# A change to a kernel

A Trainium2 kernel in Tile for eight cores. Each change is traced through the code before it is run; then its result is given, and at the end why.

## The inputs

From the reference program:

~~~python
kernel_name = 'mk_cond_seq_d1_seqx_r2_ddeab8'
~~~

The reference program's inputs, by name, type and shape, before any split over the cores:

~~~text
x: bfloat16 [32, 128, 576]
cond_1152: bfloat16 [32, 576]
L0_cond_g1: bfloat16 [1]
L0_cond_g2: bfloat16 [1]
L0_cond_qkv_w: bfloat16 [1728, 576]
L0_cond_qkv_b: bfloat16 [1728]
L0_cond_qg: bfloat16 [1]
L0_cond_kg: bfloat16 [1]
L0_cond_proj_w: bfloat16 [576, 576]
L0_cond_proj_b: bfloat16 [576]
L0_cond_fc1_w: bfloat16 [2304, 576]
L0_cond_fc1_b: bfloat16 [2304]
L0_cond_fc2_w: bfloat16 [576, 2304]
L0_cond_fc2_b: bfloat16 [576]
L0_cond_ada_w: bfloat16 [3456, 576]
L0_cond_ada_b: bfloat16 [3456]
~~~

## The kernel

This version passes the check below. Parts that the changes do not touch are left out, as marked.

~~~python
from contextlib import ExitStack
from concourse import mybir
import concourse.bass as bass
BF = mybir.dt.bfloat16
F32 = mybir.dt.float32
AF = mybir.ActivationFunctionType
ALU = mybir.AluOpType
AX = mybir.AxisListType
ALL = ("core_a", "core_b", "hbm")
D = 576
NB = 4
KC = 5
HID = 2304
NU = 2 * NB
def input_shard_spec():
    return {
        "x": (ALL, None, None),
        "L0_cond_proj_w": (ALL, None),
        "L0_cond_proj_b": (ALL,),
        "L0_cond_fc1_w": (ALL, None),
        "L0_cond_fc2_w": (ALL, None),
        "L0_cond_ada_w": (ALL, None),
        "L0_cond_ada_b": (ALL,),
    }
def kp(k):
    return 128 if k < 4 else 64
def kb(k):
    return 128 if k < 4 else 65
class Plan:
    SEM = 0.13
    COLD = 20.0
    def __init__(self):
        self.ops = []
        self.free = {}
        self.done = {}
        self.wr = {}
        self.rd = {}
        self.n = 0
    def op(self, eng, dur, fn, r=(), w=(), prio=None, lat=None, delay=0.0):
        deps = set()
        i = self.n
        self.n += 1
        for k in r:
            if k in self.wr:
                deps.add(self.wr[k])
        for k in w:
            if k in self.wr:
                deps.add(self.wr[k])
            deps.update(self.rd.get(k, ()))
        deps.discard(i)
        for k in r:
            self.rd.setdefault(k, set()).add(i)
        for k in w:
            self.wr[k] = i
            self.rd[k] = set()
        self.ops.append((i, eng, dur, fn, deps, i if prio is None else prio, self.SEM if lat is None else lat, delay))
        return i
    def run(self):
        todo = {o[0]: o for o in self.ops}
        self.ops = []
        order = []
        while todo:
            best = None
            for i, eng, dur, fn, deps, prio, lat, delay in todo.values():
                if any(d in todo for d in deps):
                    continue
                ready = max([0.0] + [self.done[d] + delay for d in deps])
                t = max(self.free.get(eng, 0.0), ready)
                key = (t, ready if eng == "DMA" else prio)
                if best is None or key < best[0]:
                    best = (key, i)
            (t, _), i = best
            _, eng, dur, fn, deps, prio, lat, delay = todo.pop(i)
            if eng == "PE" and t < self.COLD:
                dur *= 1.9
            self.free[eng] = t + dur
            self.done[i] = t + dur + lat
            order.append((t, i, eng, dur, fn))
        order.sort(key=lambda o: (o[0], o[1]))
        for o in order:
            if o[4]:
                o[4]()
        return order
def kernel(tc, ins, outs):
    nc = tc.nc
    PE, ACT, DVE, POOL, SP = nc.tensor, nc.scalar, nc.vector, nc.gpsimd, nc.sync
    x = ins["x"]
    c_in = ins["cond_1152"]
    W = {k[8:]: v for k, v in ins.items() if k.startswith("L0_cond_")}
    out = outs[0]
    GRP = [list(range(8))]
# ... lines 92 to 94 left out
    op = pl.op
    def dma(dur, fn, r=(), w=(), eng="SP"):
        n = ("issued", pl.n)
        op(eng, {"SP": 0.57, "ACT": 0.67, "POOL": 0.53}[eng], fn, r=r, w=[n], lat=1.6 if eng == "POOL" else 0.7)
        op("DMA", dur, None, r=[n], w=w, lat=0.95)
    with (
        tc.sbuf_pool(name="cst", bufs=1) as cst,
        tc.psum_pool(name="ps", bufs=1) as ps,
        tc.tile_pool(name="dram", bufs=1, space=bass.MemoryType.DRAM) as dram,
        ExitStack() as es,
    ):
        su = es.enter_context(tc.sbuf_pool(name="su", bufs=1))
        QK = [ps.tile([128, 2, 512], F32, name=f"QK{i}") for i in range(2)]
        SS = ps.tile([128, 2, 512], F32, name="SS")
        PT = [ps.tile([128, 512], F32, name=f"PT{i}") for i in range(2)]
        QKb = [t[:].bitcast(BF) for t in QK]
        SSb = SS[:].bitcast(BF)
        PTb = [t[:].bitcast(BF) for t in PT]
        c_sb = su.tile([32, D], BF, name="c_sb")
        ada_n = su.tile([108, 4, D], BF, name="ada_n")
        qkv_n = su.tile([72, 3, D], BF, name="qkv_n")
        prj_n = su.tile([72, D], BF, name="prj_n")
        fc1_n = su.tile([96, 3, D], BF, name="fc1_n")
        fc2_n = su.tile([72, HID], BF, name="fc2_n")
        b1_n = su.tile([18, 128], BF, name="b1_n")
        adaT = su.tile([128, KC, 432], BF, name="adaT")
        qkvTa = su.tile([128, 3, 216], BF, name="qkvTa")
        qkvTb = su.tile([128, 2, 216], BF, name="qkvTb")
        prjT = su.tile([128, KC, 72], BF, name="prjT")
        fc1T = su.tile([128, KC, 288], BF, name="fc1T")
        fc2T = su.tile([128, 18, 72], BF, name="fc2T")
        th = su.tile([32, D], F32, name="th")
        sc = su.tile([32, D], BF, name="sc")
        scT = su.tile([128, KC, 32], BF, name="scT")
        mod_s = su.tile([32, 432], BF, name="mod_s")
        moda = su.tile([32, 8, 432], BF, name="moda")
        gt = su.tile([32, 2, D], BF, name="gt")
        sel4 = su.tile([32, NB], BF, name="sel4")
        xs = cst.tile([128, NB, D], BF, name="xs")
        b2bc = cst.tile([128, D], BF, name="b2bc")
        scl = cst.tile([128, 4], BF, name="scl")
        ident = cst.tile([128, 128], BF, name="ident")
        ones = cst.tile([128, 128], BF, name="ones")
        nhalf = cst.tile([128, 4], F32, name="nhalf")
        wqa = cst.tile([128, 8, 3, 216], BF, name="wqa")
        wqb = cst.tile([128, 8, 2, 216], BF, name="wqb")
        wp = cst.tile([128, 8, KC, 72], BF, name="wp")
        w1 = cst.tile([128, KC, 8, 288], BF, name="w1")
        w2 = cst.tile([128, 8, 18, 72], BF, name="w2")
        gd = dram.tile([32, 2, D], BF, name="gd")
        gbc = cst.tile([128, NB, 2, D], BF, name="gbc")
        b1T = cst.tile([128, 18], F32, name="b1T")
        modT = cst.tile([128, 4, KC, NB], F32, name="modT")
        ss1 = cst.tile([128, NB], F32, name="ss1")
        rs1 = cst.tile([128, NB], F32, name="rs1")
        scf = cst.tile([128, 4], F32, name="scf")
        cg = cst.tile([128, 3], F32, name="cg")
        hT = [cst.tile([128, KC, 128], BF, name=f"hT{b}") for b in range(NB)]
        oT = [cst.tile([128, KC, 128], BF, name=f"oT{b}") for b in range(2)]
        qn = [cst.tile([128, 2, 2, 4, 64], BF, name=f"qn{i}") for i in range(3)]
        vt = [cst.tile([128, 8, 37], BF, name=f"vt{i}") for i in range(5)]
        h2T = [cst.tile([128, KC, 256], BF, name=f"h2T{i}") for i in range(2)]
        x1 = [cst.tile([128, D], F32, name=f"x1_{b}") for b in range(NB)]
        ss2 = [cst.tile([128, 1], F32, name=f"ss2_{b}") for b in range(NB)]
        rs2 = [cst.tile([128, 2], F32, name=f"rs2_{b}") for b in range(NB)]
        xn = [cst.tile([128, D], BF, name=f"xn{i}") for i in range(2)]
        jk = [cst.tile([128, D], BF, name=f"jk{i}") for i in range(2)]
        sq = cst.tile([128, 2, 8, 36], BF, name="sq")
        ssq = [cst.tile([128, 2, 2, 4], F32, name=f"ssq{i}") for i in range(2)]
        rq = [cst.tile([128, 2, 2, 4], F32, name=f"rq{i}") for i in range(2)]
        qkT = [cst.tile([128, 2, 4, 128], BF, name=f"qkT{i}") for i in range(2)]
        nm = [cst.tile([128, 8], BF, name=f"nm{i}") for i in range(2)]
        dg = [cst.tile([128, 2, 4, 128], BF, name=f"dg{i}") for i in range(2)]
        pT = [cst.tile([128, 2, 4, 128], BF, name=f"pT{i}") for i in range(2)]
        osb = [cst.tile([128, 16, 36], BF, name=f"osb{i}") for i in range(2)]
        rc = [cst.tile([128, 8], F32, name=f"rc{i}") for i in range(2)]
        tm = [cst.tile([128, 288], F32, name=f"tm{i}") for i in range(2)]
        ptn = [0]
        def next_pt():
            ptn[0] += 1
            return ptn[0] % 2
# ... lines 176 to 202 left out
        )
        dma(1.77, lambda: SP.dma_start(out=xs[:], in_=x.rearrange("b p f -> p b f")), w=["xs"])
        for i, n in enumerate(("g1", "g2", "qg", "kg")):
            dma(
                0.06,
                lambda i=i, n=n: POOL.dma_start(out=scl[:, i : i + 1], in_=W[n].rearrange("(o f) -> o f", o=1).to_broadcast([128, 1])),
                r=["ident"],
                w=[f"scl{i}"],
                eng="POOL",
            )
        dma(1.0, lambda: SP.dma_start(out=fc1_n[:], in_=W["fc1_w"].rearrange("(a p) f -> p a f", p=96)), w=["fc1n"])
        dma(0.23, lambda: SP.dma_start(out=prj_n[:], in_=W["proj_w"][:, :]), w=["prjn"])
        dma(0.01, lambda: SP.dma_start(out=prjT[64:65, 4, :], in_=W["proj_b"].rearrange("(o f) -> o f", o=1)), w=["prjT4"])
        op("ACT", 0.58, lambda: ACT.activation(th[:], c_sb[:], AF.Tanh, scale=0.5), r=["c", "acttab"], w=["th"])
        op(
            "DVE",
            0.67,
            lambda: DVE.scalar_tensor_tensor(sc[:], th[:], 1.0, c_sb[:], op0=ALU.add, op1=ALU.mult),
            r=["th"],
            w=["sc"],
        )
        op("DVE", 0.07, lambda: DVE.tensor_copy(out=sel4[:], in_=ident[0:32, bass.ds(pid_v * NB, NB)]), r=["ident"], w=["sel4"])
        def scT_pe():
            for k in range(KC):
                PE.transpose(PTb[0][: kp(k), 32 * k : 32 * k + 32], sc[:, 128 * k : 128 * k + kp(k)], ident[0:32, 0:32])
        def scT_ev():
            DVE.tensor_scalar(scT[:, 0:4, :].rearrange("p k f -> p (k f)"), PTb[0][:, 0:128], 0.5, None, op0=ALU.mult)
            DVE.tensor_scalar(scT[0:64, 4, :], PTb[0][0:64, 128:160], 0.5, None, op0=ALU.mult)
        op("PE", 0.12, scT_pe, r=["sc", "ident"], w=["PT0"])
        op("DVE", 0.22, scT_ev, r=["PT0"], w=["scT"])
        def wT(dst, src, na, p, k, kd, pap, pkey, eng, dur, r, w):
            def pe():
                for a in range(na):
                    PE.transpose(pap[: kp(k), a * p : (a + 1) * p], src[:, a, 128 * k : 128 * k + kp(k)], ident[0:p, 0:p])
            def ev():
                f = DVE.tensor_copy if eng == "DVE" else ACT.copy
                f(out=dst[: kp(k), kd, :], in_=pap[: kp(k), 0 : na * p])
            op("PE", na * p / 2300.0, pe, r=[r, "ident"], w=[pkey])
            op(eng, dur, ev, r=[pkey], w=w)
        ada_ps = [(QKb[0][:, 0], "QK0a"), (QKb[0][:, 1], "QK0b"), (QKb[1][:, 0], "QK1a"), (QKb[1][:, 1], "QK1b")]
        ada_prio = pl.n + 3
        for k in range(KC):
            a, key = ada_ps[k % 4]
            wT(adaT, ada_n, 4, 108, k, k, a, key, "DVE", 0.29, "ada", [f"adaT{k}"])
        def qkvw_pe(ks, p):
            for i, k in enumerate(ks):
                for a in range(3):
                    c = 216 * i + 72 * a
                    PE.transpose(PTb[p][: kp(k), c : c + 72], qkv_n[:, a, 128 * k : 128 * k + kp(k)], ident[0:72, 0:72])
        def qkvb_ev():
            ACT.copy(out=qkvTb[:, 0, :], in_=PTb[0][:, 0:216])
            ACT.copy(out=qkvTb[0:64, 1, :], in_=PTb[0][0:64, 216:432])
        op("PE", 0.29, lambda: qkvw_pe((0, 1, 2), 1), r=["qkv", "ident"], w=["PT1"], prio=ada_prio + 0.5)
        op("ACT", 0.59, lambda: ACT.copy(out=qkvTa[:].rearrange("p k f -> p (k f)"), in_=PTb[1][:, 0:648]), r=["PT1"], w=["qkvTa"])
        with tc.collective(replica_groups=GRP, shared_outs=[t[:] for t in (wqa, wqb, wp, w1, w2, moda)], sems=6) as cc:
            S = cc.sems
            def gather(i, dur, dst, src, r, w, pat="R p f -> S p R f"):
                def go():
                    n = cc.remote_dma_broadcast_einops(dst, src, remote_sem=S[i], repeat=pat)
                    cc.wait_inc(S[i], n, acquire=[dst])
                op("POOL", 0.1, go, r=r, w=[("issued", i)], lat=0.6)
                op("DMA", dur, None, r=[("issued", i)], w=w, lat=0.4)
# ... lines 265 to 280 left out
            op("DVE", 0.52, lambda: DVE.tensor_copy(out=mod_s[:], in_=SS[0:32, 0, 0:432]), r=["SS"], w=["mod_s"])
            for b in range(NB):
                def sqx(b=b):
                    if b % 2 == 0:
                        DVE.scalar_tensor_tensor(
                            jk[0][:], xs[:, b, :], 1.0, xs[:, b, :], op0=ALU.mult, op1=ALU.mult, accum_out=ss1[:, b : b + 1]
                        )
                    else:
                        ACT.activation(jk[1][:], xs[:, b, :], AF.Square, accum_out=ss1[:, b : b + 1])
# ... lines 290 to 297 left out
            op("POOL", 1.0, lambda: POOL.tensor_tensor(rs1[:], ss1[:], nhalf[:], op=ALU.pow), r=["ss1", "nhalf"], w=["rs1p"])
# ... lines 299 to 309 left out
            def gains():
                DVE.tensor_copy(out=scf[:], in_=scl[:])
                DVE.tensor_scalar(cg[:, 0:2], scf[:, 0:2], 24.0, None, op0=ALU.mult)
                DVE.tensor_scalar(cg[:, 2:3], scf[:, 2:3], scf[:, 3:4], 6.0 * 2.0**24, op0=ALU.mult, op1=ALU.mult)
            op("DVE", 0.4, gains, r=[f"scl{i}" for i in range(4)] + ["ss1"], w=["cg"])
            op("DVE", 0.13, lambda: DVE.tensor_scalar(rs1[:], rs1[:], cg[:, 0:1], None, op0=ALU.mult), r=["rs1p", "cg"], w=["rs1"])
            for b in range(NB):
                op("POOL", 0.14, lambda b=b: POOL.memset(hT[b][64:65, 4, :], 1.0), w=[f"hT{b}"], prio=60)
            for b in range(2):
                op("POOL", 0.14, lambda b=b: POOL.memset(oT[b][64:65, 4, :], 1.0), w=[f"oT{b}"], prio=60)
            for i, t in enumerate(qn):
                op("POOL", 0.46, lambda t=t: POOL.memset(t[:, :, :, :, 32:64].rearrange("p a w h d -> p (a w h) d"), 0.0), w=[f"qn{i}"], prio=60)
            for i, t in enumerate(vt):
                op("POOL", 0.04, lambda t=t: POOL.memset(t[:, :, 36:37], 1.0), w=[f"vt{i}"], prio=60)
            for i, t in enumerate(h2T):
                op("POOL", 0.24, lambda t=t: POOL.memset(t[64:128, 4, :], 0.0), w=[f"h2T{2 * i}", f"h2T{2 * i + 1}"], prio=60)
            def prj_pe(p):
                for k in range(KC):
                    PE.transpose(PTb[p][: kp(k), 72 * k : 72 * k + 72], prj_n[:, 128 * k : 128 * k + kp(k)], ident[0:72, 0:72])
            def prj_ev(p):
                DVE.tensor_copy(out=prjT[:, 0:4, :].rearrange("p k f -> p (k f)"), in_=PTb[p][:, 0:288])
                DVE.tensor_copy(out=prjT[0:64, 4, :], in_=PTb[p][0:64, 288:360])
            p = next_pt()
            op("PE", 0.16, lambda p=p: prj_pe(p), r=["prjn", "ident", "mm"], w=[f"PT{p}"])
            op("DVE", 0.33, lambda p=p: prj_ev(p), r=[f"PT{p}"], w=["prjT"])
            gather(3, 2.05, wp[:].rearrange("p r k f -> p r (k f)"), prjT[:].rearrange("p k f -> p (k f)"), ["prjT", "prjT4", ("issued", 2)], ["wp"])
            for k in range(KC):
                p = next_pt()
                e = "ACT" if k % 2 else "DVE"
                wT(fc1T, fc1_n, 3, 96, k, k, PTb[p], f"PT{p}", e, 0.29 if k % 2 else 0.22, "fc1n", [f"fc1T{k}"])
            late = [("issued", 2)]
            dma(1.0, lambda: POOL.dma_start(out=fc2_n[:], in_=W["fc2_w"][:, :]), r=late, w=["fc2n"], eng="POOL")
            dma(0.03, lambda: POOL.dma_start(out=b1_n[:], in_=W["fc1_b"].rearrange("(t p) -> t p", p=128)), r=late, w=["b1n"], eng="POOL")
            dma(
                0.45,
                lambda: POOL.dma_start(out=b2bc[:], in_=W["fc2_b"].rearrange("(o f) -> o f", o=1).to_broadcast([128, D])),
                r=late,
                w=["b2bc"],
                eng="POOL",
            )
            def chunks(a):
                return lambda k: a[:, 128 * k : 128 * k + 128]
            xt = [
                lambda k: (QKb[0] if k < 3 else SSb)[:, 0, 128 * k : 128 * k + 128],
                chunks(QKb[1][:, 0]),
                chunks(QKb[1][:, 1]),
                chunks(SSb[:, 1]),
            ]
            xk = [["QK0a", "SS"], ["QK1a"], ["QK1b"], ["SSb"]]
            def tr5(t, i):
                for k in range(KC):
                    PE.transpose(t(k)[: kp(k)], xn[i][:, 128 * k : 128 * k + kp(k)], ident[:])
            def modulate(t, dst, ji, b, ks, eng):
                for k in ks:
                    p = kp(k)
                    sh, s1 = modT[:p, ji, k, b : b + 1], modT[:p, ji + 1, k, b : b + 1]
                    if eng == "DVE":
                        DVE.tensor_scalar(dst[:p, k, :], t(k)[:p], s1, sh, op0=ALU.mult, op1=ALU.add)
                    else:
                        ACT.activation(dst[:p, k, :], t(k)[:p], AF.Identity, bias=sh, scale=s1)
            def x_T(b):
                op(
                    "DVE",
                    0.28,
                    lambda: DVE.tensor_scalar(xn[b % 2][:], xs[:, b, :], rs1[:, b : b + 1], None, op0=ALU.mult),
                    r=["rs1", "xs"],
                    w=[f"xn{b % 2}"],
                )
                op("PE", 0.36, lambda: tr5(xt[b], b % 2), r=[f"xn{b % 2}", "ident"], w=xk[b])
            x_T(0)
            modf = moda[:].rearrange("p r f -> p (r f)")
            JS = (0, 1, 3, 4)
            MT = [PT[i][:, 0 : 2 * KC * NB].rearrange("p (j k b) -> p j k b", j=2, k=KC) for i in range(2)]
            def mod_pe(jj, p):
                for ji in (2 * jj, 2 * jj + 1):
                    for k in range(KC):
                        PE.matmul(
                            MT[p][: kp(k), ji % 2, k, :],
                            modf[:, D * JS[ji] + 128 * k : D * JS[ji] + 128 * k + kp(k)],
                            sel4[:],
                            start=True,
                            stop=True,
                        )
            def mod_ev(jj, p):
                for a, z, pp in ((0, 4, 128), (4, 5, 64)):
                    DVE.tensor_copy(out=modT[:pp, 2 * jj, a:z, :], in_=MT[p][:pp, 0, a:z, :])
                    DVE.tensor_scalar(modT[:pp, 2 * jj + 1, a:z, :], MT[p][:pp, 1, a:z, :], 1.0, None, op0=ALU.add)
            def mod_half(jj):
                p = next_pt()
                op("PE", 0.25, lambda: mod_pe(jj, p), r=["moda", "sel4"], w=[f"PT{p}"])
                op("DVE", 0.32, lambda: mod_ev(jj, p), r=[f"PT{p}"], w=[f"modT{jj}"])
# ... lines 401 to 414 left out
            op("DVE", 1.26, lambda: modulate(xt[2], hT[2], 0, 2, range(KC), "DVE"), r=["modT0", "QK1b"], w=["hT2", "hT2b"])
            op("ACT", 1.72, lambda: modulate(xt[3], hT[3], 0, 3, range(KC), "ACT"), r=["modT0", "SSb"], w=["hT3", "hT3b"])
            mod_half(1)
            dma(0.2, lambda: SP.dma_start(out=gd[:], in_=gt[:]), r=["gt"], w=["gd"])
            dma(
                3.4,
                lambda: SP.dma_start(
                    out=gbc[:].rearrange("p b w f -> p (b w f)"),
                    in_=gd[bass.ds(pid_s * NB, NB)].rearrange("b w f -> (b w f)").rearrange("(o f) -> o f", o=1).to_broadcast([128, NB * 2 * D]),
                ),
                r=["gd"],
                w=["gbc"],
            )
            landed = cst.tile([1, 2], BF, name="landed")
            op("POOL", 0.1, lambda: POOL.tensor_copy(out=landed[:], in_=gbc[0:1, 0, 0, 0:2]), r=["gbc"], w=["landed"])
            gather(4, 8.2, w1[:], fc1T[:], [f"fc1T{k}" for k in range(KC)] + ["landed"], ["w1"], "R p k f -> S p k R f")
            def qkv_mm(u, j):
                b, hf = divmod(u, 2)
                o = QK[u % 2][:, j, 0:432].rearrange("p (w r f) -> p r w f", w=3, r=2)
                for k in range(KC):
                    wsl = wqa[:, :, k, :] if k < 3 else wqb[:, :, k - 3, :]
                    PE.matmul(
                        o,
                        hT[b][: kb(k), k, :],
                        wsl[: kb(k), 4 * hf + 2 * j : 4 * hf + 2 * j + 2, :].rearrange("p r (w f) -> p r w f", w=3),
                        start=(k == 0),
                        stop=(k == KC - 1),
                    )
# ... lines 443 to 470 left out
                op("DVE", 0.08, lambda: DVE.tensor_scalar(ssq[s][:], ssq[s][:], 1e-24, None, op0=ALU.max), r=[f"ssq{s}"], w=[f"ssq{s}"], prio=pr + 3)
# ... lines 472 to 494 left out
            def tr(u, pr):
                q, p, s = qn[u % 3], next_pt(), u % 2
                def pe():
                    for w in range(2):
                        for i in range(4):
                            c = 512 * w + 128 * i
                            PE.transpose(PTb[p][:, c : c + 128], q[:, i // 2, w, 2 * (i % 2) : 2 * (i % 2) + 2, :].rearrange("p h d -> p (h d)"), ident[:])
                op("PE", 0.5, pe, r=[f"qn{u % 3}", "ident"], w=[f"PT{p}"], prio=pr)
                op("ACT", 0.9, lambda: ACT.copy(out=qkT[s][:].rearrange("p w i k -> p (w i k)"), in_=PTb[p]), r=[f"PT{p}"], w=[f"qkT{s}"], prio=pr + 1)
            SV = SS[:].rearrange("p a (i k) -> p a i k", i=4)
            def s_mm(s, l, last):
                for i in range(4):
                    for par in range(2):
                        p0 = 64 * par
                        PE.matmul(
                            SV[:, par, i, :],
                            qkT[s][p0 : p0 + 36, l, i, :],
                            qkT[s][p0 : p0 + 36, 1 - l, i, :],
                            start=(i == 0),
                            stop=(last and i == 3),
                        )
# ... lines 516 to 542 left out
            def sT_exp(u, pr):
                s = u % 2
                def pe():
                    s_mm(s, 1, False)
                    for par in range(2):
                        PE.matmul(SS[:, par], ones[:], dg[s][:, par].rearrange("p i k -> p (i k)"), start=False, stop=True)
                op("PE", 1.0, pe, r=[f"qkT{s}", f"dg{s}", "ones"], w=["SS"], prio=pr)
                op("ACT", 0.9, lambda: ACT.activation(pT[s][:], SV, AF.Exp), r=["SS"], w=[f"pT{s}"], prio=pr + 1)
            def pv(u, pr):
                b, hf = divmod(u, 2)
                v, p, s = vt[u % 5], next_pt(), u % 2
                o = PT[p][:, 0:296].rearrange("p (h d) -> p h d", d=37)
                def pe():
                    for par in range(2):
                        for i in range(4):
                            PE.matmul(o[:, 2 * i + par, :], pT[s][:, par, i, :], v[:, 2 * i + par, :], start=True, stop=True)
# ... lines 559 to 569 left out
                )
            def step(i, mid=()):
                b = 10000 + 100 * i
                if 0 <= i + 2 < NU:
                    qkv(i + 2, b)
                if 0 <= i - 1 < NU:
                    pv(i - 1, b + 10)
                if 0 <= i < NU:
                    sT_exp(i, b + 20)
                if 0 <= i + 1 < NU:
                    tr(i + 1, b + 30)
                for j, (f, a) in enumerate(mid):
                    f(a, b + 40 + 5 * j)
                if 0 <= i + 1 < NU:
                    smax(i + 1, b + 60)
            step(-2)
            def fc2w_pe(q, p):
                for i in range(9):
                    PE.transpose(PTb[p][:, 72 * i : 72 * i + 72], fc2_n[:, 128 * (9 * q + i) : 128 * (9 * q + i + 1)], ident[0:72, 0:72])
            def fc2w_ev(q, p):
                o, i = fc2T[:, 9 * q : 9 * q + 9, :].rearrange("p k f -> p (k f)"), PTb[p][:, 0:648]
                if q:
                    DVE.tensor_copy(out=o, in_=i)
                else:
                    ACT.copy(out=o, in_=i)
            for q in range(2):
                p = next_pt()
                op("PE", 0.29, lambda q=q, p=p: fc2w_pe(q, p), r=["fc2n", "ident"], w=[f"PT{p}"], prio=9890)
                op("DVE" if q else "ACT", 0.4 if q else 0.6, lambda q=q, p=p: fc2w_ev(q, p), r=[f"PT{p}"], w=[f"fc2T{q}"])
            gather(5, 7.4, w2[:].rearrange("p r k f -> p r (k f)"), fc2T[:].rearrange("p k f -> p (k f)"), ["fc2T0", "fc2T1"], ["w2"])
            p = next_pt()
            op("PE", 0.03, lambda p=p: PE.transpose(PTb[p][:, 0:18], b1_n[:], ident[0:18, 0:18]), r=["b1n", "ident"], w=[f"PT{p}"])
            op("DVE", 0.08, lambda p=p: DVE.tensor_copy(out=b1T[:], in_=PTb[p][:, 0:18]), r=[f"PT{p}"], w=["b1T"])
            step(-1)
            with tc.manual_schedule():
                pl.run()
        es.close()
        lt = es.enter_context(tc.sbuf_pool(name="lt", bufs=1, reuse_waits="tile"))
        gT = [lt.tile([128, 18, 256], BF, name=f"gT{i}") for i in range(2)]
        og = [lt.tile([128, 8, D], BF, name=f"og{b}") for b in range(NB)]
        yb = [lt.tile([128, D], BF, name=f"yb{b}") for b in range(NB)]
        def d1(b, pr):
            p = next_pt()
            of = osb[b % 2][:].rearrange("p h d -> p (h d)")
            def pe():
                for k in range(KC):
                    PE.transpose(PTb[p][: kp(k), 128 * k : 128 * k + 128], of[:, 128 * k : 128 * k + kp(k)], ident[:])
            def ev():
                DVE.tensor_copy(out=oT[b % 2][:, 0:4, :].rearrange("p k f -> p (k f)"), in_=PTb[p][:, 0:512])
                DVE.tensor_copy(out=oT[b % 2][0:64, 4, :], in_=PTb[p][0:64, 512:640])
            op("PE", 0.35, pe, r=[f"osb{b % 2}0", f"osb{b % 2}1", "ident"], w=[f"PT{p}"], prio=pr)
            op("DVE", 0.46, ev, r=[f"PT{p}"], w=[f"oT{b % 2}"], prio=pr + 1)
        def d2(b, pr):
            for g in range(2):
                p = next_pt()
                sl = slice(288 * g, 288 * g + 288)
                def pe(p=p, g=g):
                    for k in range(KC):
                        PE.matmul(
                            PT[p][:, 0:288], oT[b % 2][: kb(k), k, :], wp[: kb(k), 4 * g : 4 * g + 4, k, :], start=(k == 0), stop=(k == KC - 1)
                        )
                op("PE", 0.74, pe, r=[f"oT{b % 2}", "wp"], w=[f"PT{p}"], prio=pr)
                op(
                    "DVE",
                    0.37,
                    lambda p=p, g=g, sl=sl: DVE.tensor_tensor(tm[g][:], PT[p][:, 0:288], gbc[:, b, 0, sl], op=ALU.mult),
                    r=[f"PT{p}", "gbc"],
                    w=[f"tm{g}"],
                    prio=pr + 1,
                )
                op(
                    "POOL",
                    0.69,
                    lambda g=g, sl=sl: POOL.tensor_tensor(x1[b][:, sl], tm[g][:], xs[:, b, sl], op=ALU.add),
                    r=[f"tm{g}", "xs"],
                    w=[f"x1{b}{g}"],
                    prio=pr + 2,
                )
            xk = [f"x1{b}0", f"x1{b}1"]
            op("ACT", 0.67, lambda: ACT.activation(jk[b % 2][:], x1[b][:], AF.Square, accum_out=ss2[b][:]), r=xk, w=[f"jk{b % 2}", f"ss2{b}"], prio=pr + 3)
            op("DVE", 0.07, lambda: DVE.tensor_scalar(rs2[b][:, 0:1], ss2[b][:], 1e-24, None, op0=ALU.max), r=[f"ss2{b}"], w=[f"rs2{b}"], prio=pr + 3)
            op(
                "POOL",
                0.51,
                lambda: POOL.tensor_tensor(rs2[b][:, 1:2], rs2[b][:, 0:1], nhalf[:, 0:1], op=ALU.pow),
                r=[f"rs2{b}"],
                w=[f"rs2{b}"],
                prio=pr + 3,
            )
        def d3(b, pr):
            p = next_pt()
            xk = [f"x1{b}0", f"x1{b}1"]
            op(
                "DVE",
                0.49,
                lambda: DVE.tensor_scalar(xn[b % 2][:], x1[b][:], rs2[b][:, 1:2], cg[:, 1:2], op0=ALU.mult, op1=ALU.mult),
                r=xk + [f"rs2{b}", "cg"],
                w=[f"xn{b % 2}"],
                prio=pr,
            )
            op("PE", 0.35, lambda: tr5(chunks(PTb[p]), b % 2), r=[f"xn{b % 2}", "ident"], w=[f"PT{p}"], prio=pr + 1)
            op(
                "ACT",
                1.72,
                lambda: modulate(chunks(PTb[p]), h2T[b // 2][:, :, 128 * (b % 2) : 128 * (b % 2) + 128], 2, b, range(KC), "ACT"),
                r=[f"PT{p}", "modT1"],
                w=[f"h2T{b}"],
                prio=pr + 2,
            )
        def d4(b, pr):
            xk = [f"x1{b}0", f"x1{b}1"]
            op("POOL", 1.35, lambda: POOL.tensor_tensor(x1[b][:], x1[b][:], yb[b][:], op=ALU.add), r=[f"yb{b}"], w=xk, prio=pr)
        w1f = w1[:].rearrange("p k r f -> p k (r f)")
        fn = [0]
        def fc1_pre(b, t0, t1, pr):
            s = fn[0] % 2
            fn[0] += 1
            c = slice(128 * (b % 2), 128 * (b % 2) + 128)
            p = QK[s][:].rearrange("p a (t f) -> p (a t) f", f=128)
            def pe(t):
                for k in range(KC):
                    PE.matmul(
                        p[:, t - t0, :], w1f[:, k, 128 * t : 128 * t + 128], h2T[b // 2][:, k, c], start=(k == 0), stop=(k == KC - 1)
                    )
            for t in range(t0, t1):
                op("PE", 0.33, lambda t=t: pe(t), r=["w1", f"h2T{b}"], w=[f"QK{s}{'ab'[(t - t0) // 4]}"], prio=pr)
            op(
                "DVE",
                0.07 + 0.133 * (t1 - t0),
                lambda: DVE.tensor_tensor(
                    gT[b // 2][:, t0:t1, c], p[:, 0 : t1 - t0, :], b1T[:, t0:t1].unsqueeze(2).to_broadcast([128, t1 - t0, 128]), op=ALU.add
                ),
                r=[f"QK{s}a", f"QK{s}b", "b1T"],
                w=[f"gT{b}.{t}" for t in range(t0, t1)],
                prio=pr + 1,
            )
        def gelu(b, t0, t1, pr, first=False):
            g = gT[b // 2][:, t0:t1, 128 * (b % 2) : 128 * (b % 2) + 128]
            ks = [f"gT{b}.{t}" for t in range(t0, t1)]
            op(
                "ACT",
                0.2 + 0.092 * (t1 - t0) + 1.3 * first,
                lambda: ACT.activation(g, g, AF.Gelu_apprx_tanh),
                r=ks + [f"pT{i}" for i in range(2)],
                w=ks,
                prio=pr,
            )
        def fc1(i, pr):
            for t in range(18):
                s, j = (fn[0] // 2) % 2, fn[0] % 2
                fn[0] += 1
                key = f"QK{s}{'ab'[j]}"
                def pe(t=t, s=s, j=j):
                    for k in range(KC):
                        PE.matmul(QK[s][:, j, 0:256], w1f[:, k, 128 * t : 128 * t + 128], h2T[i][:, k, :], start=(k == 0), stop=(k == KC - 1))
                op("PE", 0.66, pe, r=["w1", f"h2T{2 * i}", f"h2T{2 * i + 1}"], w=[key], prio=pr)
                op(
                    "ACT",
                    0.36,
                    lambda t=t, s=s, j=j: ACT.activation(gT[i][:, t, :], QK[s][:, j, 0:256], AF.Gelu_apprx_tanh, bias=b1T[:, t : t + 1]),
                    r=[key, "b1T"],
                    w=[f"gT{2 * i}.{t}", f"gT{2 * i + 1}.{t}"],
                    prio=pr + 1,
                )
        def fc2(b, pr, split=False):
            if b % 2 == 0:
                pp, keys = [SS[:, g, 0:288] for g in range(2)], ["SS", "SS"]
            else:
                pp, keys = [PT[g][:, 0:288] for g in range(2)], ["PT0", "PT1"]
            def pe(ts, gs):
                for t in ts:
                    for g in gs:
                        PE.matmul(
                            pp[g],
                            gT[b // 2][:, t, 128 * (b % 2) : 128 * (b % 2) + 128],
                            w2[:, 4 * g : 4 * g + 4, t, :],
                            start=(t == 0),
                            stop=(t == 17),
                        )
            for gs in ((0,), (1,)) if split else ((0, 1),):
                for t in range(0, 18, 3):
                    ts = range(t, t + 3)
                    op(
                        "PE",
                        0.44 * len(gs),
                        lambda ts=ts, gs=gs: pe(ts, gs),
                        r=["w2"] + [f"gT{b}.{t}" for t in ts],
                        w=[keys[g] for g in gs],
                        prio=pr,
                    )
                for g in gs:
                    sl = slice(288 * g, 288 * g + 288)
                    op(
                        "DVE",
                        0.37,
                        lambda g=g, sl=sl: DVE.tensor_tensor(tm[g][:], pp[g], gbc[:, b, 1, sl], op=ALU.mult),
                        r=[keys[g], "gbc"],
                        w=[f"tm{g}"],
                        prio=pr + 1,
                    )
                    op(
                        "DVE",
                        0.37,
                        lambda g=g, sl=sl: DVE.tensor_tensor(yb[b][:, sl], tm[g][:], x1[b][:, sl], op=ALU.add),
                        r=[f"tm{g}", f"x1{b}{g}"],
                        w=[f"yb{b}"],
                        prio=pr + 1,
                    )
        ov = out.rearrange("(r b) p f -> b p r f", b=NB)
        cc2 = []
        def out_b(b, pr):
            def go():
                if not cc2:
                    cc2.append(es.enter_context(tc.collective(replica_groups=GRP, shared_outs=[t[:] for t in og], sems=NB)))
                cc = cc2[0]
                n = cc.remote_dma_broadcast_einops(og[b][:], yb[b][:], remote_sem=cc.sems[b], repeat="R p f -> S p R f")
                cc.wait_inc(cc.sems[b], n, acquire=[og[b][:]])
            op("POOL", 0.1, go, r=[f"yb{b}"], w=[("issued", "o", b)], lat=0.6, prio=pr)
            op("DMA", 3.28, None, r=[("issued", "o", b)], w=[f"og{b}"], lat=0.4)
            dma(3.58, lambda: SP.dma_start(out=ov[b], in_=og[b][:]), r=[f"og{b}"], w=[f"out{b}"])
        step(0)
        step(1)
        step(2, [(d1, 0)])
        for b in range(NB):
            op("POOL", 1.23, lambda b=b: POOL.tensor_tensor(yb[b][:], gbc[:, b, 1, :], b2bc[:], op=ALU.mult), r=["gbc", "b2bc", "pT1"], w=[f"yb{b}"], prio=50000 + b)
        step(3, [(d2, 0)])
        step(4, [(d3, 0), (d1, 1)])
        step(5, [(d2, 1)])
        fc1_pre(0, 0, 8, 10590)
        step(6, [(d3, 1), (d1, 2)])
        fc1_pre(0, 8, 16, 10690)
        step(7, [(d2, 2)])
        fc1_pre(0, 16, 18, 10790)
        fc1_pre(1, 0, 6, 10795)
        step(8, [(d3, 2), (d1, 3)])
        d4(0, 10850)
        d4(1, 10851)
        gelu(0, 0, 9, 10860, True)
        gelu(0, 9, 18, 10861)
        fc1_pre(1, 6, 14, 10870)
        d2(3, 10880)
        fc1_pre(1, 14, 18, 10890)
        gelu(1, 0, 9, 10900)
        gelu(1, 9, 18, 10901)
        fc2(0, 10910)
        out_b(0, 10920)
        d3(3, 10905)
        fc2(1, 10930)
        out_b(1, 10940)
        d4(2, 10950)
        d4(3, 10951)
        fc1(1, 10960)
        fc2(2, 10970)
        out_b(2, 10980)
        fc2(3, 10990)
        out_b(3, 11000)
        with tc.manual_schedule():
            pl.run()
        cc2[0]
        es.close()
~~~

## The check

Each version is built for the chip and then run in the instruction-level simulator with its race detector on. The run must end, and the outputs must be finite and agree with the reference within bounds. A version can fail by a data race, a semaphore race, a deadlock, NaN or inf, wrong values, a read of memory that it has not written, or a refusal by the build. The simulator fills memory that was never written with NaN and refuses most reads of bytes that still belong to an earlier tile. Tile gives a tile its slot at its first write; tiles of one tag take their slots in the order in which the code first writes them, while other ready work may be reordered; a deadlock over slots is found when the kernel is built.

## Change 1, to the kernel above

~~~diff
--- before.py
+++ after.py
@@ -18,6 +18,7 @@
         "L0_cond_proj_w": (ALL, None),
         "L0_cond_proj_b": (ALL,),
         "L0_cond_fc1_w": (ALL, None),
+        "L0_cond_fc1_b": (ALL,),
         "L0_cond_fc2_w": (ALL, None),
         "L0_cond_ada_w": (ALL, None),
         "L0_cond_ada_b": (ALL,),
@@ -116,7 +117,6 @@
         prj_n = su.tile([72, D], BF, name="prj_n")
         fc1_n = su.tile([96, 3, D], BF, name="fc1_n")
         fc2_n = su.tile([72, HID], BF, name="fc2_n")
-        b1_n = su.tile([18, 128], BF, name="b1_n")
         adaT = su.tile([128, KC, 432], BF, name="adaT")
         qkvTa = su.tile([128, 3, 216], BF, name="qkvTa")
         qkvTb = su.tile([128, 2, 216], BF, name="qkvTb")
@@ -143,7 +143,6 @@
         w2 = cst.tile([128, 8, 18, 72], BF, name="w2")
         gd = dram.tile([32, 2, D], BF, name="gd")
         gbc = cst.tile([128, NB, 2, D], BF, name="gbc")
-        b1T = cst.tile([128, 18], F32, name="b1T")
         modT = cst.tile([128, 4, KC, NB], F32, name="modT")
         ss1 = cst.tile([128, NB], F32, name="ss1")
         rs1 = cst.tile([128, NB], F32, name="rs1")
@@ -211,6 +210,7 @@
                 eng="POOL",
             )
         dma(1.0, lambda: SP.dma_start(out=fc1_n[:], in_=W["fc1_w"].rearrange("(a p) f -> p a f", p=96)), w=["fc1n"])
+        dma(0.01, lambda: SP.dma_start(out=fc1T[64:65, 4, :], in_=W["fc1_b"].rearrange("(o f) -> o f", o=1)), w=["fc1T4"])
         dma(0.23, lambda: SP.dma_start(out=prj_n[:], in_=W["proj_w"][:, :]), w=["prjn"])
         dma(0.01, lambda: SP.dma_start(out=prjT[64:65, 4, :], in_=W["proj_b"].rearrange("(o f) -> o f", o=1)), w=["prjT4"])
         op("ACT", 0.58, lambda: ACT.activation(th[:], c_sb[:], AF.Tanh, scale=0.5), r=["c", "acttab"], w=["th"])
@@ -323,6 +323,7 @@
                 op("POOL", 0.04, lambda t=t: POOL.memset(t[:, :, 36:37], 1.0), w=[f"vt{i}"], prio=60)
             for i, t in enumerate(h2T):
                 op("POOL", 0.24, lambda t=t: POOL.memset(t[64:128, 4, :], 0.0), w=[f"h2T{2 * i}", f"h2T{2 * i + 1}"], prio=60)
+                op("POOL", 0.24, lambda t=t: POOL.memset(t[64:65, 4, :], 1.0), w=[f"h2T{2 * i}", f"h2T{2 * i + 1}"], prio=60)
             def prj_pe(p):
                 for k in range(KC):
                     PE.transpose(PTb[p][: kp(k), 72 * k : 72 * k + 72], prj_n[:, 128 * k : 128 * k + kp(k)], ident[0:72, 0:72])
@@ -336,10 +337,9 @@
             for k in range(KC):
                 p = next_pt()
                 e = "ACT" if k % 2 else "DVE"
-                wT(fc1T, fc1_n, 3, 96, k, k, PTb[p], f"PT{p}", e, 0.29 if k % 2 else 0.22, "fc1n", [f"fc1T{k}"])
+                wT(fc1T, fc1_n, 3, 96, k, k, PTb[p], f"PT{p}", e, 0.29 if k % 2 else 0.22, "fc1n", [f"fc1T{k}."])
             late = [("issued", 2)]
             dma(1.0, lambda: POOL.dma_start(out=fc2_n[:], in_=W["fc2_w"][:, :]), r=late, w=["fc2n"], eng="POOL")
-            dma(0.03, lambda: POOL.dma_start(out=b1_n[:], in_=W["fc1_b"].rearrange("(t p) -> t p", p=128)), r=late, w=["b1n"], eng="POOL")
             dma(
                 0.45,
                 lambda: POOL.dma_start(out=b2bc[:], in_=W["fc2_b"].rearrange("(o f) -> o f", o=1).to_broadcast([128, D])),
@@ -427,7 +427,7 @@
             )
             landed = cst.tile([1, 2], BF, name="landed")
             op("POOL", 0.1, lambda: POOL.tensor_copy(out=landed[:], in_=gbc[0:1, 0, 0, 0:2]), r=["gbc"], w=["landed"])
-            gather(4, 8.2, w1[:], fc1T[:], [f"fc1T{k}" for k in range(KC)] + ["landed"], ["w1"], "R p k f -> S p k R f")
+            gather(4, 8.2, w1[:], fc1T[:], [f"fc1T{k}." for k in range(KC)] + ["fc1T4", "landed"], ["w1"], "R p k f -> S p k R f")
             def qkv_mm(u, j):
                 b, hf = divmod(u, 2)
                 o = QK[u % 2][:, j, 0:432].rearrange("p (w r f) -> p r w f", w=3, r=2)
@@ -597,16 +597,14 @@
                 op("PE", 0.29, lambda q=q, p=p: fc2w_pe(q, p), r=["fc2n", "ident"], w=[f"PT{p}"], prio=9890)
                 op("DVE" if q else "ACT", 0.4 if q else 0.6, lambda q=q, p=p: fc2w_ev(q, p), r=[f"PT{p}"], w=[f"fc2T{q}"])
             gather(5, 7.4, w2[:].rearrange("p r k f -> p r (k f)"), fc2T[:].rearrange("p k f -> p (k f)"), ["fc2T0", "fc2T1"], ["w2"])
-            p = next_pt()
-            op("PE", 0.03, lambda p=p: PE.transpose(PTb[p][:, 0:18], b1_n[:], ident[0:18, 0:18]), r=["b1n", "ident"], w=[f"PT{p}"])
-            op("DVE", 0.08, lambda p=p: DVE.tensor_copy(out=b1T[:], in_=PTb[p][:, 0:18]), r=[f"PT{p}"], w=["b1T"])
             step(-1)
             with tc.manual_schedule():
                 pl.run()
         es.close()
         lt = es.enter_context(tc.sbuf_pool(name="lt", bufs=1, reuse_waits="tile"))
         gT = [lt.tile([128, 18, 256], BF, name=f"gT{i}") for i in range(2)]
-        og = [lt.tile([128, 8, D], BF, name=f"og{b}") for b in range(NB)]
+        og = [lt.tile([128, 8, D], BF, name=f"og{b}") for b in range(NB - 1)]
+        ogp = {3 + g: lt.tile([128, 8, w], BF, name=f"ogp{g}") for g, w in enumerate((216, 216, 144))}
         yb = [lt.tile([128, D], BF, name=f"yb{b}") for b in range(NB)]
         def d1(b, pr):
             p = next_pt()
@@ -681,28 +679,36 @@
             op("POOL", 1.35, lambda: POOL.tensor_tensor(x1[b][:], x1[b][:], yb[b][:], op=ALU.add), r=[f"yb{b}"], w=xk, prio=pr)
         w1f = w1[:].rearrange("p k r f -> p k (r f)")
         fn = [0]
-        def fc1_pre(b, t0, t1, pr):
-            s = fn[0] % 2
-            fn[0] += 1
+        def fc1(b, pr, direct):
             c = slice(128 * (b % 2), 128 * (b % 2) + 128)
-            p = QK[s][:].rearrange("p a (t f) -> p (a t) f", f=128)
-            def pe(t):
-                for k in range(KC):
-                    PE.matmul(
-                        p[:, t - t0, :], w1f[:, k, 128 * t : 128 * t + 128], h2T[b // 2][:, k, c], start=(k == 0), stop=(k == KC - 1)
-                    )
-            for t in range(t0, t1):
-                op("PE", 0.33, lambda t=t: pe(t), r=["w1", f"h2T{b}"], w=[f"QK{s}{'ab'[(t - t0) // 4]}"], prio=pr)
-            op(
-                "DVE",
-                0.07 + 0.133 * (t1 - t0),
-                lambda: DVE.tensor_tensor(
-                    gT[b // 2][:, t0:t1, c], p[:, 0 : t1 - t0, :], b1T[:, t0:t1].unsqueeze(2).to_broadcast([128, t1 - t0, 128]), op=ALU.add
-                ),
-                r=[f"QK{s}a", f"QK{s}b", "b1T"],
-                w=[f"gT{b}.{t}" for t in range(t0, t1)],
-                prio=pr + 1,
-            )
+            for t0 in range(0, 18, 4):
+                n = min(4, 18 - t0)
+                s, j = (fn[0] // 2) % 2, fn[0] % 2
+                fn[0] += 1
+                key = f"QK{s}{'ab'[j]}"
+                def pe(i, t0=t0, s=s, j=j):
+                    for k in range(KC):
+                        PE.matmul(
+                            QK[s][:, j, 128 * i : 128 * i + 128],
+                            w1f[:, k, 128 * (t0 + i) : 128 * (t0 + i) + 128],
+                            h2T[b // 2][:, k, c],
+                            start=(k == 0),
+                            stop=(k == KC - 1),
+                        )
+                for i in range(n):
+                    op("PE", 0.33, lambda i=i, pe=pe: pe(i), r=["w1", f"h2T{b}"], w=[key], prio=pr)
+                def ev(t0=t0, s=s, j=j, n=n):
+                    o = gT[b // 2][:, t0 : t0 + n, c]
+                    i = QK[s][:, j, 0 : 128 * n].rearrange("p (t f) -> p t f", f=128)
+                    if direct:
+                        ACT.activation(o, i, AF.Gelu_apprx_tanh)
+                    else:
+                        DVE.tensor_copy(out=o, in_=i)
+                w = [f"gT{b}.{t}" for t in range(t0, t0 + n)]
+                if direct:
+                    op("ACT", 0.2 + 0.092 * n, ev, r=[key, "pT0", "pT1"], w=w, prio=pr)
+                else:
+                    op("DVE", 0.07 + 0.133 * n, ev, r=[key], w=w, prio=pr)
         def gelu(b, t0, t1, pr, first=False):
             g = gT[b // 2][:, t0:t1, 128 * (b % 2) : 128 * (b % 2) + 128]
             ks = [f"gT{b}.{t}" for t in range(t0, t1)]
@@ -710,120 +716,107 @@
                 "ACT",
                 0.2 + 0.092 * (t1 - t0) + 1.3 * first,
                 lambda: ACT.activation(g, g, AF.Gelu_apprx_tanh),
-                r=ks + [f"pT{i}" for i in range(2)],
+                r=ks + ["pT0", "pT1"],
                 w=ks,
                 prio=pr,
             )
-        def fc1(i, pr):
-            for t in range(18):
-                s, j = (fn[0] // 2) % 2, fn[0] % 2
-                fn[0] += 1
-                key = f"QK{s}{'ab'[j]}"
-                def pe(t=t, s=s, j=j):
-                    for k in range(KC):
-                        PE.matmul(QK[s][:, j, 0:256], w1f[:, k, 128 * t : 128 * t + 128], h2T[i][:, k, :], start=(k == 0), stop=(k == KC - 1))
-                op("PE", 0.66, pe, r=["w1", f"h2T{2 * i}", f"h2T{2 * i + 1}"], w=[key], prio=pr)
-                op(
-                    "ACT",
-                    0.36,
-                    lambda t=t, s=s, j=j: ACT.activation(gT[i][:, t, :], QK[s][:, j, 0:256], AF.Gelu_apprx_tanh, bias=b1T[:, t : t + 1]),
-                    r=[key, "b1T"],
-                    w=[f"gT{2 * i}.{t}", f"gT{2 * i + 1}.{t}"],
-                    prio=pr + 1,
-                )
-        def fc2(b, pr, split=False):
+        ov = out.rearrange("(r b) p f -> b p r f", b=NB)
+        cc2 = []
+        pieces = [[(0, 4), (4, 8)], [(0, 4), (4, 8)], [(0, 4), (4, 8)], [(0, 3), (3, 6), (6, 8)]]
+        def fc2(b, pr, together):
             if b % 2 == 0:
-                pp, keys = [SS[:, g, 0:288] for g in range(2)], ["SS", "SS"]
+                banks = [(SS[:, 0], "SS"), (SS[:, 1], "SSb")]
             else:
-                pp, keys = [PT[g][:, 0:288] for g in range(2)], ["PT0", "PT1"]
+                banks = [(PT[0][:], "PT0"), (PT[1][:], "PT1"), (SS[:, 0], "SS")]
             def pe(ts, gs):
                 for t in ts:
                     for g in gs:
+                        r0, r1 = pieces[b][g]
                         PE.matmul(
-                            pp[g],
+                            banks[g][0][:, 0 : 72 * (r1 - r0)],
                             gT[b // 2][:, t, 128 * (b % 2) : 128 * (b % 2) + 128],
-                            w2[:, 4 * g : 4 * g + 4, t, :],
+                            w2[:, r0:r1, t, :],
                             start=(t == 0),
                             stop=(t == 17),
                         )
-            for gs in ((0,), (1,)) if split else ((0, 1),):
+            n = len(pieces[b])
+            for gs in [range(n)] if together else [[g] for g in range(n)]:
                 for t in range(0, 18, 3):
                     ts = range(t, t + 3)
                     op(
                         "PE",
-                        0.44 * len(gs),
+                        sum(0.11 * (pieces[b][g][1] - pieces[b][g][0]) for g in gs),
                         lambda ts=ts, gs=gs: pe(ts, gs),
                         r=["w2"] + [f"gT{b}.{t}" for t in ts],
-                        w=[keys[g] for g in gs],
+                        w=[banks[g][1] for g in gs],
                         prio=pr,
                     )
                 for g in gs:
-                    sl = slice(288 * g, 288 * g + 288)
+                    r0, r1 = pieces[b][g]
+                    sl = slice(72 * r0, 72 * r1)
+                    m = tm[g % 2][:, 0 : 72 * (r1 - r0)]
                     op(
                         "DVE",
-                        0.37,
-                        lambda g=g, sl=sl: DVE.tensor_tensor(tm[g][:], pp[g], gbc[:, b, 1, sl], op=ALU.mult),
-                        r=[keys[g], "gbc"],
-                        w=[f"tm{g}"],
-                        prio=pr + 1,
+                        0.07 + 0.075 * (r1 - r0),
+                        lambda g=g, sl=sl, m=m: DVE.tensor_tensor(m, banks[g][0][:, 0 : sl.stop - sl.start], gbc[:, b, 1, sl], op=ALU.mult),
+                        r=[banks[g][1], "gbc"],
+                        w=[f"tm{g % 2}"],
+                        prio=pr,
                     )
                     op(
                         "DVE",
-                        0.37,
-                        lambda g=g, sl=sl: DVE.tensor_tensor(yb[b][:, sl], tm[g][:], x1[b][:, sl], op=ALU.add),
-                        r=[f"tm{g}", f"x1{b}{g}"],
-                        w=[f"yb{b}"],
-                        prio=pr + 1,
+                        0.07 + 0.075 * (r1 - r0),
+                        lambda sl=sl, m=m: DVE.tensor_tensor(yb[b][:, sl], m, x1[b][:, sl], op=ALU.add),
+                        r=[f"tm{g % 2}", f"x1{b}0", f"x1{b}1"],
+                        w=[f"yb{b}.{g}"],
+                        prio=pr,
                     )
-        ov = out.rearrange("(r b) p f -> b p r f", b=NB)
-        cc2 = []
-        def out_b(b, pr):
+                if not together:
+                    send(b, gs[0], gs[0] + 1, pr)
+            if together:
+                send(b, 0, n, pr)
+        sn = [0]
+        def send(b, g0, g1, pr):
+            i = sn[0]
+            sn[0] += 1
+            r0, r1 = pieces[b][g0][0], pieces[b][g1 - 1][1]
+            sl = slice(72 * r0, 72 * r1)
+            o = og[b][:, :, sl] if (r0, r1) == (0, 8) else ogp[i][:]
             def go():
                 if not cc2:
-                    cc2.append(es.enter_context(tc.collective(replica_groups=GRP, shared_outs=[t[:] for t in og], sems=NB)))
+                    outs_ = [og[b][:] for b in range(NB - 1)] + [t[:] for t in ogp.values()]
+                    cc2.append(es.enter_context(tc.collective(replica_groups=GRP, shared_outs=outs_, sems=NB - 1 + len(ogp))))
                 cc = cc2[0]
-                n = cc.remote_dma_broadcast_einops(og[b][:], yb[b][:], remote_sem=cc.sems[b], repeat="R p f -> S p R f")
-                cc.wait_inc(cc.sems[b], n, acquire=[og[b][:]])
-            op("POOL", 0.1, go, r=[f"yb{b}"], w=[("issued", "o", b)], lat=0.6, prio=pr)
-            op("DMA", 3.28, None, r=[("issued", "o", b)], w=[f"og{b}"], lat=0.4)
-            dma(3.58, lambda: SP.dma_start(out=ov[b], in_=og[b][:]), r=[f"og{b}"], w=[f"out{b}"])
-        step(0)
-        step(1)
-        step(2, [(d1, 0)])
+                n = cc.remote_dma_broadcast_einops(o, yb[b][:, sl], remote_sem=cc.sems[i], repeat="R p f -> S p R f")
+                cc.wait_inc(cc.sems[i], n, acquire=[o])
+            op("POOL", 0.1, go, r=[f"yb{b}.{g}" for g in range(g0, g1)], w=[("issued", "o", i)], lat=0.6, prio=pr)
+            op("DMA", 0.41 * (r1 - r0), None, r=[("issued", "o", i)], w=[f"og{i}"], lat=0.4)
+            dma(0.447 * (r1 - r0), lambda: SP.dma_start(out=ov[b][:, :, sl], in_=o), r=[f"og{i}"], w=[f"out{i}"])
         for b in range(NB):
-            op("POOL", 1.23, lambda b=b: POOL.tensor_tensor(yb[b][:], gbc[:, b, 1, :], b2bc[:], op=ALU.mult), r=["gbc", "b2bc", "pT1"], w=[f"yb{b}"], prio=50000 + b)
+            op("POOL", 1.23, lambda b=b: POOL.tensor_tensor(yb[b][:], gbc[:, b, 1, :], b2bc[:], op=ALU.mult), r=["gbc", "b2bc", "pT1"], w=[f"yb{b}"] + [f"yb{b}.{g}" for g in range(3)], prio=50000 + b)
         step(3, [(d2, 0)])
         step(4, [(d3, 0), (d1, 1)])
         step(5, [(d2, 1)])
-        fc1_pre(0, 0, 8, 10590)
+        fc1(0, 20000, False)
         step(6, [(d3, 1), (d1, 2)])
-        fc1_pre(0, 8, 16, 10690)
+        fc1(1, 20010, False)
         step(7, [(d2, 2)])
-        fc1_pre(0, 16, 18, 10790)
-        fc1_pre(1, 0, 6, 10795)
         step(8, [(d3, 2), (d1, 3)])
-        d4(0, 10850)
-        d4(1, 10851)
-        gelu(0, 0, 9, 10860, True)
-        gelu(0, 9, 18, 10861)
-        fc1_pre(1, 6, 14, 10870)
+        d4(0, 20020)
+        d4(1, 20020)
+        for b in range(2):
+            gelu(b, 0, 8, 20020, b == 0)
+            gelu(b, 8, 18, 20020)
         d2(3, 10880)
-        fc1_pre(1, 14, 18, 10890)
-        gelu(1, 0, 9, 10900)
-        gelu(1, 9, 18, 10901)
-        fc2(0, 10910)
-        out_b(0, 10920)
+        fc2(0, 20030, True)
         d3(3, 10905)
-        fc2(1, 10930)
-        out_b(1, 10940)
-        d4(2, 10950)
-        d4(3, 10951)
-        fc1(1, 10960)
-        fc2(2, 10970)
-        out_b(2, 10980)
-        fc2(3, 10990)
-        out_b(3, 11000)
+        fc2(1, 20040, True)
+        d4(2, 20050)
+        d4(3, 20050)
+        fc1(2, 20050, True)
+        fc1(3, 20060, True)
+        fc2(2, 20070, True)
+        fc2(3, 20080, False)
         with tc.manual_schedule():
             pl.run()
-        cc2[0]
         es.close()
~~~

### Trace

1. The hunks in order.
 - `input_shard_spec`: `L0_cond_fc1_b` becomes sharded eight ways.
 - `b1_n` and `b1T` are removed.
 - A DMA writes `fc1T[64:65, 4, :]` under key `fc1T4`.
 - A second Pool memset sets `h2T` row 64 of chunk 4 to 1.0.
 - The fc1T evacuation keys become `fc1T{k}.`, and gather 4 reads those keys plus `fc1T4`.
 - The b1 transpose is removed.
 - `og` has three tiles, and `ogp` has tiles of widths 216, 216 and 144.
 - `fc1_pre` and the old `fc1` become one `fc1` over QK banks, four 128-column groups to a bank.
 - `fc2` uses `pieces` and `banks` with SS, SSb, PT0 and PT1, and `send` replaces `out_b`.
 - In the closing calls `step(0)`, `step(1)` and `step(2, [(d1, 0)])` are among the removed lines. Priorities change and the bare `cc2[0]` goes.

2. Bias shape. fc1_b was read whole as `"(t p) -> t p", p=128` into 18 rows, so it has 2304 values. One eighth is 288, the width of `fc1T[64:65, 4, :]`. The shard order matches fc1_w, which is also sharded on its first dim and fills 288 rows (96 × 3). The shapes agree.

3. Bias row and its key. Could the transpose evacuation overwrite row 64? `wT` writes `dst[: kp(k), kd, :]` with kp(4) = 64, so rows 0 to 63 only. The row and the evacuation are disjoint, and gather 4 lists both `fc1T4` and `fc1T4.`. Rows 65 to 127 of chunk 4 meet zeros in h2T. Whether a left-out line fills them is not visible, but the change does not add that read: the old `fc1_pre` also used `h2T[b // 2][:, k, c]` with all 128 rows.

4. The h2T memsets. The first zeroes rows 64 to 127 and the second sets row 64 to 1.0, both on Pool and sharing keys, so the plan emits them in order. Both write partition 64, which is served by the same Q7 core in each instruction. `modulate` writes `dst[:p]` with p = 64 for k = 4, so the ones row survives. The bias then enters as 1.0 × fc1_b.

5. New `fc1`. t0 runs 0, 4, 8, 12, 16 with n = 4, 4, 4, 4, 2. Each bank holds up to 4 × 128 = 512 fp32, exactly 2 KiB. Each group ends (k = 4) before the next begins, and the Trainium skill's PSUM page says `first_mm` clears bits and not data, so completed groups in one bank keep their values. A VectorE or ScalarE reader takes key `QK..` after all n groups. These operands are legal.

6. `fc2` and `send`. For b = 0 to 2 there are two pieces of 288 columns. For b = 3 the pieces are 216, 216 and 144. The send counter gives 0, 1, 2 for the whole sends and 3, 4, 5 for the pieces, matching the keys `3 + g` of `ogp` and the six semaphores `NB - 1 + len(ogp)`. Every piece of b = 3 has its own bank: PT0, PT1, SS.

7. Space. Old og: 4 × 8 × 576 × 2 = 36,864 bytes per partition. New: 3 × 9216 + 8 × 576 × 2 = 36,864. The total does not grow, and b1T and b1_n are gone.

8. The removed steps. Are `step(0)`, `step(1)` and `step(2, [(d1, 0)])` re-added anywhere? The b1 hunk keeps `step(-1)` followed directly by the first `pl.run()`. The closing hunk goes from `send` to the yb loop and then `step(3, [(d2, 0)])`. No plus line carries them, and no loop calls `step`.

9. Running `step` by hand with what remains.
 - step(-2): `qkv(0)` only.
 - step(-1): `qkv(1)`, `tr(0)`, `smax(0)`.
 - step(3): `qkv(5)`, `pv(2)`, `sT_exp(3)`, `tr(4)`, d2(0), `smax(4)`.

 Missing altogether: `qkv(2..4)`, `pv(0)`, `pv(1)`, `sT_exp(0..2)`, `tr(1..3)`, `smax(1..3)` and `d1(0)`.

10. Who writes the operands of step(3)?
 - `pv(2)` has s = 0 and reads `pT[s][:, par, i, :]`, that is pT[0]. The printed writer is `ACT.activation(pT[s][:], SV, AF.Exp)` in `sT_exp(u)`. For s = 0, units 0 and 2 are gone, and unit 4 comes in step(4), which records its write after this read. So pT[0] has no write before its first read.
 - `pv(2)` also uses vt[2], whose unit is 2; `qkv(2)` is gone. Its body is left out, so only the printed memset of column 36 is known.
 - `sT_exp(3)` has s = 1 and reads `qkT[s][p0 : p0 + 36, l, i, :]`. qkT[1] is written by `tr` of an odd unit; `tr(1)` and `tr(3)` are gone and `tr(5)` is in step(4).

11. Could `Plan` delay these reads until a writer has run? In `op`, a read adds a dependency only `if k in self.wr`. `pT0` and `qkT1` have no entry in `self.wr`, so no edge is made. The later writers instead depend on these readers through `self.rd`, so the read is always emitted first.

12. d2(0) in step(3) reads `oT[b % 2][: kb(k), k, :]`. Its evacuation is in `d1(0)`, which was removed with step(2). Only row 64 of chunk 4 in oT[0] is set, by the memset, so this is another unwritten read. Attention for units 0 and 1, which feed block 0, is never computed either.

13. Ranking. The new bias path, banks, sends and space all hold on the printed lines. The missing steps fail on every schedule: the first second-phase matmuls read pT[0], qkT[1] and, outside its memset row, oT[0] with no earlier write. NaN downstream and wrong values in block 0 would only follow from that. The builder might object to a tile that is read before it has a slot, but the fault is the same unwritten read. The forecast is a read of memory that was never written.

Verdict before the run: it reads memory that it has not written, or goes out of bounds (chance of passing: 3 in 100).

### Result

The version read memory that it had not written, or went out of bounds.

~~~text
concourse.bass_interp.WorkerFailure: Worker process crashed during simulation: 1 (exit code 1), 2 (exit code 1), 3 (exit code 1), 4 (exit code 1), 5 (exit code 1), 6 (exit code 1), 8 (exit code 1)
Worker 1 raised RuntimeError: Attempt to read data for sbuf tensor pT0_194 (id: 85) accessed memory that's uninitialized
(The other workers' errors are in this exception's `raised`, and on stderr.)
~~~

## Trying a fix

Steps 8 to 11 of the trace already found this: the message's pT0_194 is the tile pT[0], read by pv(2) in step(3), while sT_exp(0) and sT_exp(2) went with the removed step(0) and step(2, [(d1, 0)]). Those calls must return before the yb loop; d1(0) and qkT[1] return with them.

~~~diff
--- before.py
+++ after.py
@@ -793,4 +793,7 @@
             op("DMA", 0.41 * (r1 - r0), None, r=[("issued", "o", i)], w=[f"og{i}"], lat=0.4)
             dma(0.447 * (r1 - r0), lambda: SP.dma_start(out=ov[b][:, :, sl], in_=o), r=[f"og{i}"], w=[f"out{i}"])
+        step(0)
+        step(1)
+        step(2, [(d1, 0)])
         for b in range(NB):
             op("POOL", 1.23, lambda b=b: POOL.tensor_tensor(yb[b][:], gbc[:, b, 1, :], b2bc[:], op=ALU.mult), r=["gbc", "b2bc", "pT1"], w=[f"yb{b}"] + [f"yb{b}.{g}" for g in range(3)], prio=50000 + b)
~~~

The three calls restore every unit's qkv, tr, smax, sT_exp and pv, and d1(0), in the passing kernel's order, so pT[0], qkT[1] and oT[0] have writers. They add no tile or semaphore. The remaining risk is a second fault hidden so far: the bias row in fc1T beside a left-out fill likely keyed fc1T4, or the split sends. Both hold on the printed lines, so a pass is likely. Chance of passing: 90 in 100.

The patched version passed the check.

The run confirms that restoring the three calls cures the fault, in the simulator only, as the patched version was not run on a chip. The patch gives up nothing of the change, and no other place needs mending. The try's "must return before the yb loop" is stricter than the cause asks: the reads need the calls ahead of `step(3, [(d2, 0)])`, and a place between the loop and that call was not tried. The forecast's "Both hold on the printed lines" is too wide: a fill of `fc1T` keyed `fc1T4` is a guess at left-out lines. The pass shows no fault there or in the sends, but neither was tested alone.

## Why change 1 failed

The rule comes from the check: a version can fail by a read of memory that it has not written, here a matmul's read of pT[0]. `Plan.op` adds a read dependency only `if k in self.wr`, so the planner cannot supply a missing producer. Before the change, the same three calls stood ahead of `step(3, [(d2, 0)])` and put a write before each such read. A chip run would be harmed too (not run): without `pv(0)`, `pv(1)` and `d1(0)`, block 0 would be built from leftover bytes.

The trace in hindsight. Steps 8 to 11 decided it: the missing calls, the hand run of `step`, the operand without a writer, and the absent edge in `Plan`. Recounted, the missing units in step 9, the 36,864 bytes in step 7, and the six sends and semaphores in step 6 all hold.

For pT[0], the edge through `self.rd` in step 11 rests on the `op` call in `pv`, which is left out.

The result settles the doubt in step 13 over a builder refusal: the program was built, and the simulator stopped it. The message shows nothing of the qkT[1] and oT[0] reads of steps 10 and 12. In the patched version both have writers again: `tr(3)` in `step(2, [(d1, 0)])`, and `d1(0)` itself. Steps 3 and 10 set aside left-out lines (rows 65 to 127 of fc1T chunk 4, the body of `qkv`), and the finding did not need them.

To carry over. When a rewrite removes a block that also holds calls into a software pipeline, list each removed call and look for its return. In a planner that makes no edge for a key with no recorded writer, check that every remaining read still has an earlier write.
